# A change to a kernel

A Trainium2 kernel in Tile. Each change is traced through the code before it is run; then its result is given, and at the end why.

## The inputs

From the reference program:

~~~python
kernel_name = 'mk_conv_preact_d2_conv_nchw512_8a238e'
~~~

The reference program's inputs, by name, type and shape:

~~~text
x: float32 [8, 512, 32, 32]
L0_conv_cv1_w: float32 [512, 512, 1, 1]
L0_conv_cv1_bn: float32 [4, 512]
L0_conv_cv2_w: float32 [512, 1024, 1, 1]
L0_conv_cv2_bn: float32 [4, 512]
L0_conv_m_cv1_w: float32 [2, 256, 256, 3, 3]
L0_conv_m_cv1_bn: float32 [2, 4, 256]
L0_conv_m_qkv_w: float32 [2, 768, 256, 1, 1]
L0_conv_m_rw: float32 [2, 1, 4, 64, 1, 32]
L0_conv_m_rh: float32 [2, 1, 4, 64, 32, 1]
L0_conv_m_cv2_w: float32 [2, 256, 256, 1, 1]
L0_conv_m_cv2_bn: float32 [2, 4, 256]
L1_conv_conv: float32 [512, 512, 1, 1]
L1_conv_S: float32 [512, 16]
L1_conv_T: float32 [512, 16]
~~~

## The kernel

This version passes the check below. Lines that stand in the diff are not repeated here, as marked.

~~~python
from contextlib import ExitStack
import concourse.bass as bass
import concourse.tile as tile
from concourse import mybir
from concourse.bass import ts
# ... lines 6 to 15 stand in the diff
IT = 2
F = 32
HW = F * F
HALF = 512
NBLK = 2
# ... lines 21 to 42 stand in the diff
        return ps_t.tile([P, HALF], F32, tag="bank", name=name)
    def whole(ps):
# ... lines 45 to 85 stand in the diff
    nc.gpsimd.memset(gmat, 1.0 / 16.0)
# ... lines 87 to 97 stand in the diff
    nc.gpsimd.tensor_tensor(bn_s, bn_b, mhalf, ALU.pow)
    nc.vector.tensor_tensor(bn_s, bn_s, bn_sb[:, 0], ALU.mult)
    nc.vector.tensor_tensor(bn_b, bn_sb[:, 2], bn_s, ALU.mult)
# ... lines 101 to 296 stand in the diff
        nc.vector.tensor_copy(gi, gi_i)
        full = [P, 2 * CT, NG]
        sc = s_sb.rearrange("p a k g -> p (a k) g")
        cols = small.tile([P, 4, 2 * CT], F32, tag="cols", bufs=1, name="cols")
        top, rsum, gain, idx = (cols[:, j] for j in range(4))
        def wide(v):
            return v.unsqueeze(2).to_broadcast(full)
        e, oh, lower = scr[:, 1], scr[:, 2], scr[:, 3]
        nc.vector.tensor_reduce(top, sc, AX.X, ALU.max)
        nc.vector.tensor_tensor(e, sc, wide(top), ALU.subtract)
        nc.scalar.activation(e, e, AF.Exp)
        nc.vector.tensor_reduce(rsum, e, AX.X, ALU.add)
        nc.vector.reciprocal(rsum, rsum)
        nc.vector.tensor_tensor(e, e, wide(rsum), ALU.mult)
        nc.vector.tensor_reduce(gain, e, AX.X, ALU.max)
        nc.vector.tensor_tensor(oh, e, wide(gain), ALU.is_equal)
        nc.vector.tensor_tensor(oh, oh, gi, ALU.mult)
# ... lines 314 to 320 stand in the diff
                nc.tensor.transpose(ps[:NG, ts(k, P)], oh[:, CT * a + k], ident)
            nc.vector.tensor_copy(oht[:, a], ps[:NG])
# ... lines 323 to 334 stand in the diff
            terms.append((tri, oh[:, CT + k]))
# ... lines 336 to 396 stand in the diff
    from concourse.bass_utils import run_bass_kernel_spmd
    a = {k: np.asarray(v) for k, v in inputs.items()}
# ... lines 399 to 416 stand in the diff
        "conv": tiled(a["L1_conv_conv"][:, :, 0, 0]),
        "s": tiled(a["L1_conv_S"]),
        "t": tiled(a["L1_conv_T"]),
    }
    nc = bacc.Bacc("TRN2", target_bir_lowering=False, num_devices=1)
    given, args = {}, []
    for name, v in arrays.items():
        v = np.ascontiguousarray(v)
        given[f"in_{name}"] = v
        args.append(nc.dram_tensor(f"in_{name}", v.shape, mybir.dt.from_np(v.dtype), kind="ExternalInput").ap())
    args.append(nc.dram_tensor("out_0", (NB, 512, HW), F32, kind="ExternalOutput").ap())
    with tile.TileContext(nc) as tc:
        conv_preact_kernel(tc, *args)
    r = run_bass_kernel_spmd(nc, [given], core_ids=[0])
    return r.results[0]["out_0"].reshape(NB, 512, F, F)
~~~

## The check

Each version is built for the chip and then run in the instruction-level simulator with its race detector on. The run must end, and the outputs must be finite and agree with the reference within bounds. A version can fail by a data race, a semaphore race, a deadlock, NaN or inf, wrong values, a read of memory that it has not written, or a refusal by the build. The simulator fills memory that was never written with NaN and refuses most reads of bytes that still belong to an earlier tile. Tile gives a tile its slot at its first write; tiles of one tag take their slots in the order in which the code first writes them, while other ready work may be reordered; a deadlock over slots is found when the kernel is built. The race detector takes semaphore waits and drains, with what follows from them, as order. Queue order serves between TensorE's matmuls and transposes, except in the row-tile case below; on another engine it does not order a compute instruction's write after an earlier compute instruction's read, whatever the distance. It also counts as data races, when nothing orders them, two engines on one PSUM bank and 32-partition quadrant, reads included; two matmuls from different row tiles of one tiling mode into one bank and quadrant; and two Pool instructions in which different Q7 cores both read or both write the same 16 partitions, the cores being counted from each operand's start partition. A wait on an engine's compute instruction covers its earlier compute instructions. Most reads of SBUF or PSUM bytes last written under another tensor's name are refused, padding included.

## Change 1, to the kernel above

~~~diff
--- before.py
+++ after.py
@@ -6,10 +6,13 @@
 from concourse.masks import make_identity
 from concourse._compat import with_exitstack
 F32 = mybir.dt.float32
+F32R = mybir.dt.float32r
+BF16 = mybir.dt.bfloat16
 AF = mybir.ActivationFunctionType
 ALU = mybir.AluOpType
 AX = mybir.AxisListType
 PSUM = bass.MemoryType.PSUM
+DRAM = bass.MemoryType.DRAM
 P = 128
 NB = 8
 CT = 4
@@ -21,22 +24,33 @@
 HD = 64
 NG = 16
 QB = 256
+NJ = HW // P
+WT = F // 4
+PT = 6
+POINTS = (1, 2, 3, 4, 0, 5)
+RP = (F + 2) * WT
 BN_CV1, BN_CV2, BN_M1, BN_M2, BN_ALL = 0, 4, 8, 12, 16
+W_CV1, W_CV2, W_BLK = 0, 2, 6
+N_M1 = 9
+N_MID, N_LD, N_W, N_Y, N_CV, N_T = 26, 4, 4, 4, 6, 3
 @with_exitstack
-def conv_preact_kernel(ctx: ExitStack, tc: tile.TileContext, x, cv1, cv2, mcv1, qkv, mcv2, bn, rw, rh, conv, s_in, t_in, out):
+def conv_preact_kernel(ctx: ExitStack, tc: tile.TileContext, x, win, taps, bn, rw, rh, conv, s_in, t_in, out):
     nc = tc.nc
     const = ctx.enter_context(tc.tile_pool(name="const", bufs=1))
-    big = ctx.enter_context(tc.tile_pool(name="big", bufs=6))
-    mid = ctx.enter_context(tc.tile_pool(name="mid", bufs=4))
-    xpool = ctx.enter_context(tc.tile_pool(name="xpool", bufs=8))
+    pool = ctx.enter_context(tc.tile_pool(name="pool", bufs=1))
     small = ctx.enter_context(tc.tile_pool(name="small", bufs=2))
+    dram = ctx.enter_context(tc.tile_pool(name="dram", bufs=1, space=DRAM))
     ps_a = ctx.enter_context(tc.tile_pool(name="ps_a", bufs=2, space=PSUM))
     ps_t = ctx.enter_context(tc.tile_pool(name="ps_t", bufs=2, space=PSUM))
     ps_o = ctx.enter_context(tc.tile_pool(name="ps_o", bufs=2, space=PSUM))
-    def big_tile(name, shape=(P, 2, HW)):
-        return big.tile(list(shape), F32, tag="big", name=name)
-    def mid_tile(name, shape=(P, HW)):
-        return mid.tile(list(shape), F32, tag="mid", name=name)
+    def mid(name, shape=(P, HW), dt=F32):
+        return pool.tile(list(shape), dt, tag="mid", bufs=N_MID, name=name)
+    def ld(name, shape=(P, HW)):
+        return pool.tile(list(shape), F32, tag="ld", bufs=N_LD, name=name)
+    def half_parts(name):
+        return pool.tile([P, 2, HALF], F32R, tag="cv", bufs=N_CV, name=name)
+    def half_tile(name):
+        return pool.tile([P, HALF], F32, tag="t", bufs=N_T, name=name)
     def acc_tile(name):
         return ps_a.tile([P, 2, HALF], F32, tag="acc", name=name)
     def bank(name):
@@ -45,41 +59,42 @@
         return ps.rearrange("p h n -> p (h n)")
     def rows(ap):
         return ap.rearrange("p (r c) -> p r c", c=F)
+    def rounded(dst, src, eng):
+        if eng == "v":
+            nc.vector.tensor_copy(dst, src)
+        elif eng == "p":
+            nc.gpsimd.tensor_scalar(dst, src, 1.0, 1.0, ALU.mult, ALU.mult)
+        else:
+            nc.scalar.copy(dst, src)
+    def rest(dst, src, h, eng):
+        (nc.vector if eng == "v" else nc.gpsimd).tensor_tensor(dst, src, h, ALU.subtract)
+    def parts(name, src, hi="v", lo="v"):
+        h, l = mid(f"{name}_h", dt=F32R), mid(f"{name}_l", dt=F32R)
+        rounded(h, src, hi)
+        rest(l, src, h, lo)
+        return h, l
+    def split(p, src, hi="v", lo="v"):
+        rounded(p[:, 0], src, hi)
+        rest(p[:, 1], src, p[:, 0], lo)
     def load_x(n):
         tiles = []
         for k in range(CT):
-            t = xpool.tile([P, HW], F32, tag="x", name=f"x_{n}_{k}")
+            t = ld(f"x_{n}_{k}")
             nc.sync.dma_start(out=t, in_=x[n, ts(k, P), :])
             tiles.append(t)
         return tiles
-    xs = load_x(0)
+    xs0 = load_x(0)
     bn_sb = const.tile([P, 4, BN_ALL], F32, name="bn_sb")
     nc.scalar.dma_start(out=bn_sb, in_=bn)
-    w_cv1 = const.tile([P, CT, 512], F32, name="w_cv1")
-    nc.scalar.dma_start(out=w_cv1, in_=cv1)
     s_sb = const.tile([P, 2, CT, NG], F32, name="s_sb")
     nc.scalar.dma_start(out=s_sb[:, 0], in_=s_in)
     nc.scalar.dma_start(out=s_sb[:, 1], in_=t_in)
-    w_m1 = [const.tile([P, IT, 9, 256], F32, name=f"w_m1_{i}") for i in range(NBLK)]
-    w_qkv = [const.tile([P, IT, 768], F32, name=f"w_qkv_{i}") for i in range(NBLK)]
-    w_m2 = [const.tile([P, IT, 256], F32, name=f"w_m2_{i}") for i in range(NBLK)]
-    w_cv2 = const.tile([P, 2 * CT, 512], F32, name="w_cv2")
     rw_sb = const.tile([P, NBLK, IT, F], F32, name="rw_sb")
     rh_sb = const.tile([P, NBLK, IT, F], F32, name="rh_sb")
-    def load_weights():
-        nc.sync.dma_start(out=w_m1[0], in_=mcv1[0])
-        nc.scalar.dma_start(out=w_qkv[0], in_=qkv[0])
-        nc.scalar.dma_start(out=rw_sb, in_=rw)
-        nc.scalar.dma_start(out=rh_sb, in_=rh)
-        nc.scalar.dma_start(out=w_m2[0], in_=mcv2[0])
-        nc.sync.dma_start(out=w_m1[1], in_=mcv1[1])
-        nc.sync.dma_start(out=w_qkv[1], in_=qkv[1])
-        nc.sync.dma_start(out=w_m2[1], in_=mcv2[1])
-        nc.sync.dma_start(out=w_cv2, in_=cv2)
+    nc.scalar.dma_start(out=rw_sb, in_=rw)
+    nc.scalar.dma_start(out=rh_sb, in_=rh)
     ident = const.tile([P, P], F32, name="ident")
     make_identity(nc, ident)
-    ones = const.tile([P, P], F32, name="ones")
-    nc.gpsimd.memset(ones, 1.0)
     mhalf = const.tile([P, BN_ALL], F32, name="mhalf")
     nc.gpsimd.memset(mhalf, -0.5)
     gmat = const.tile([P, P], F32, name="gmat")
@@ -87,11 +102,6 @@
     g3 = gmat.rearrange("p (g e) -> p g e", e=16)
     nc.gpsimd.affine_select(out=g3, in_=g3, pattern=[[-16, 8], [0, 16]], compare_op=ALU.is_ge, fill=0.0, base=0, channel_multiplier=1)
     nc.gpsimd.affine_select(out=g3, in_=g3, pattern=[[16, 8], [0, 16]], compare_op=ALU.is_ge, fill=0.0, base=15, channel_multiplier=-1)
-    ypad = [const.tile([P, IT, F + 2, F + 2], F32, name=f"ypad{i}") for i in range(NBLK)]
-    for t in ypad:
-        nc.vector.memset(t, 0.0)
-    def inside(i, k):
-        return ypad[i][:, k, 1 : F + 1, 1 : F + 1]
     bn_s = const.tile([P, BN_ALL], F32, name="bn_s")
     bn_b = const.tile([P, BN_ALL], F32, name="bn_b")
     nc.vector.tensor_scalar_add(bn_b, bn_sb[:, 3], 1e-3)
@@ -101,196 +111,372 @@
     nc.vector.tensor_tensor(bn_b, bn_sb[:, 1], bn_b, ALU.subtract)
     def bn_silu(dst, src, col):
         nc.scalar.activation(dst, src, AF.Silu, bias=bn_b[:, col : col + 1], scale=bn_s[:, col : col + 1])
+    class Chunk:
+        def __init__(self, name):
+            self.name, self.uses = name, 0
+            self.d = dram.tile([P, 2, 1024], F32, name=f"wd_{name}")
+        def put(self, src, at=0, hi="a", lo="v"):
+            n = src.shape[-1]
+            h, l = mid(f"ph_{self.name}_{at}", (P, n), F32R), mid(f"pl_{self.name}_{at}", (P, n), F32R)
+            rounded(h, src, hi)
+            rest(l, src, h, lo)
+            nc.sync.dma_start(out=self.d[:, 0, at : at + n], in_=h.bitcast(F32))
+            nc.sync.dma_start(out=self.d[:, 1, at : at + n], in_=l.bitcast(F32))
+        def get(self):
+            self.uses += 1
+            t = pool.tile([P, 2, 1024], F32R, tag="w", bufs=N_W, name=f"w_{self.name}_{self.uses}")
+            nc.sync.dma_start(out=t.bitcast(F32), in_=self.d)
+            return t
+    def unit(chunk, u, m=P):
+        return chunk[:, 0, u * P : u * P + m], chunk[:, 1, u * P : u * P + m]
+    chunks = {}
+    def plain_weights(first, count, lo="v"):
+        for i in range(first, first + count):
+            t = ld(f"win_{i}")
+            nc.sync.dma_start(out=t, in_=win[i])
+            chunks[i] = Chunk(f"c{i}")
+            chunks[i].put(t, lo=lo)
+    m1 = [[Chunk(f"m1_{i}_{j}") for j in range(N_M1)] for i in range(NBLK)]
+    def conv3_weights(i):
+        e, v = nc.gpsimd, nc.vector
+        for co in range(IT):
+            for dy in range(3):
+                name = f"{i}_{co}_{dy}"
+                w = mid(f"tap_{name}", (P, 3, 256))
+                nc.sync.dma_start(out=w, in_=taps[i, co, dy])
+                u = mid(f"u_{name}", (P, 4, 256))
+                s = mid(f"us_{name}", (P, 4, 256))
+                h, l, hl = (mid(f"m1{j}_{name}", (P, 4, 256), F32R) for j in range(3))
+                e.tensor_tensor(s[:, 0], w[:, 0], w[:, 2], ALU.add)
+                v.scalar_tensor_tensor(s[:, 1], w[:, 0], 0.25, w[:, 2], ALU.mult, ALU.add)
+                v.tensor_tensor(u[:, 0], s[:, 0], w[:, 1], ALU.add)
+                v.tensor_tensor(u[:, 1], s[:, 0], w[:, 1], ALU.subtract)
+                v.scalar_tensor_tensor(u[:, 2], w[:, 1], 0.5, s[:, 1], ALU.mult, ALU.add)
+                v.scalar_tensor_tensor(u[:, 3], w[:, 1], -0.5, s[:, 1], ALU.mult, ALU.add)
+                v.tensor_scalar(s[:, 0:2], u[:, 0:2], -1.0 / 6.0, None, ALU.mult)
+                v.tensor_scalar(s[:, 2:4], u[:, 2:4], 1.0 / 6.0, None, ALU.mult)
+                e.tensor_scalar(u[:, 0], w[:, 0], 0.25, 1.0, ALU.mult, ALU.mult)
+                nc.scalar.copy(h, s)
+                nc.scalar.copy(hl[:, 0], u[:, 0])
+                nc.scalar.copy(hl[:, 1], w[:, 2])
+                v.tensor_tensor(l, s, h, ALU.subtract)
+                e.tensor_tensor(hl[:, 2], u[:, 0], hl[:, 0], ALU.subtract)
+                e.tensor_tensor(hl[:, 3], w[:, 2], hl[:, 1], ALU.subtract)
+                for p in range(PT):
+                    c, at = divmod(((co * PT + p) * 3 + dy) * 256, 1024)
+                    for j, t in enumerate((h, l)):
+                        src = t[:, p] if p < 4 else hl[:, p - 4 + 2 * j]
+                        nc.sync.dma_start(out=m1[i][c].d[:, j, at : at + 256], in_=src.bitcast(F32))
     class GroupNorm:
         def __init__(self, name, tiles):
             self.name, self.tiles = name, tiles
             self.mv = small.tile([P, CT, 2], F32, tag="mv", name=f"mv_{name}")
-        def stats(self, k):
-            st = small.tile([P, 2, 6], F32, tag="st", name=f"st_{self.name}_{k}")
-            for h in range(2):
-                nc.vector.bn_stats(st[:, h], self.tiles[k][:, ts(h, HALF)])
-            nc.vector.bn_aggr(self.mv[:, k], st.rearrange("p h s -> p (h s)"))
-        def mean(self):
+            self.st = small.tile([P, CT, 2, 6], F32, tag="st", name=f"st_{name}")
+        def stats(self, k, h):
+            nc.vector.bn_stats(self.st[:, k, h], self.tiles[k][:, ts(h, HALF)])
+            if h == 1:
+                nc.vector.bn_aggr(self.mv[:, k], self.st[:, k].rearrange("p h s -> p (h s)"))
+        def finish(self):
             ps = bank(f"gm_{self.name}")
             nc.tensor.matmul(ps[:, :CT], gmat, self.mv[:, :, 0], start=True, stop=True)
-            self.gm = small.tile([P, CT], F32, tag="gm", name=f"gms_{self.name}")
-            nc.vector.tensor_copy(self.gm, ps[:, :CT])
-            self.d = small.tile([P, CT], F32, tag="gd", name=f"gd_{self.name}")
-            nc.vector.tensor_tensor(self.d, self.mv[:, :, 0], self.gm, ALU.subtract)
-            nc.vector.tensor_tensor(self.d, self.d, self.d, ALU.mult)
-            nc.vector.tensor_tensor(self.d, self.d, self.mv[:, :, 1], ALU.add)
-        def var(self):
+            gm = small.tile([P, CT], F32, tag="gm", name=f"gms_{self.name}")
+            nc.vector.tensor_copy(gm, ps[:, :CT])
+            d = small.tile([P, CT], F32, tag="gd", name=f"gd_{self.name}")
+            nc.vector.tensor_tensor(d, self.mv[:, :, 0], gm, ALU.subtract)
+            nc.vector.tensor_tensor(d, d, d, ALU.mult)
+            nc.vector.tensor_tensor(d, d, self.mv[:, :, 1], ALU.add)
             ps = bank(f"gv_{self.name}")
-            nc.tensor.matmul(ps[:, :CT], gmat, self.d, start=True, stop=True)
+            nc.tensor.matmul(ps[:, :CT], gmat, d, start=True, stop=True)
             v = small.tile([P, CT], F32, tag="gv", name=f"gvs_{self.name}")
             nc.vector.tensor_scalar_add(v, ps[:, :CT], 1e-5)
             self.rstd = small.tile([P, CT], F32, tag="gr", name=f"gr_{self.name}")
             nc.gpsimd.tensor_tensor(self.rstd, v, mhalf[:, :CT], ALU.pow)
             self.off = small.tile([P, CT], F32, tag="go", name=f"go_{self.name}")
-            nc.vector.scalar_tensor_tensor(self.off, self.gm, -1.0, self.rstd, ALU.mult, ALU.mult)
-        def apply(self):
-            xn = [big_tile(f"xn_{self.name}_{j}") for j in range(2)]
-            for k in range(CT):
-                nc.vector.tensor_scalar(
-                    xn[k // 2][:, k % 2], self.tiles[k], self.rstd[:, k : k + 1], self.off[:, k : k + 1], ALU.mult, ALU.add
-                )
-            return xn
-    def accumulate(ps, terms):
-        for n, (w, rhs) in enumerate(terms):
-            for h in range(2):
-                moving = rhs(h)
-                dst = ps[:, h]
-                if len(moving.shape) == 3:
-                    dst = rows(dst)
-                nc.tensor.matmul(dst, w, moving, start=(n == 0), stop=(n == len(terms) - 1))
-    def flat(t):
-        return lambda h: t[:, ts(h, HALF)]
-    def window(i, k, dy, dx):
-        return lambda h: ypad[i][:, k, 16 * h + dy : 16 * h + dy + 16, dx : dx + F]
-    def conv1(n, xn, after=()):
-        y0 = big_tile(f"y0_{n}")
-        for co in range(CT):
-            ps = acc_tile(f"cv1_{n}_{co}")
-            accumulate(ps, [(w_cv1[:, k, ts(co, P)], flat(xn[k // 2][:, k % 2])) for k in range(CT)])
-            if co < IT:
-                bn_silu(y0[:, co], whole(ps), BN_CV1 + co)
-            else:
-                bn_silu(inside(0, co - IT), rows(whole(ps)), BN_CV1 + co)
-            if co < len(after):
-                after[co]()
-        return y0
-    def qk_step(name, q, k, hp, it):
-        pss = [acc_tile(f"lg_{name}_{h}") for h in range(2)]
-        for jh in range(2):
-            for h in range(2):
-                r = slice(HD * h, HD * h + HD)
-                nc.tensor.matmul(pss[h][:, jh], q[r, hp, ts(it, P)], k[r, hp, ts(jh, HALF)], start=True, stop=True)
-        res = []
+            nc.vector.scalar_tensor_tensor(self.off, gm, -1.0, self.rstd, ALU.mult, ALU.mult)
+        def apply(self, k, h):
+            name = f"xn_{self.name}_{k}_{h}"
+            t, p = half_tile(name), half_parts(f"{name}_p")
+            nc.gpsimd.tensor_scalar(
+                t, self.tiles[k][:, ts(h, HALF)], self.rstd[:, k : k + 1], self.off[:, k : k + 1], ALU.mult, ALU.add
+            )
+            split(p, t, hi="a")
+            return p
+    def accumulate(ps, terms, halves=(0, 1)):
+        for n, ((wh, wl), (xh, xl)) in enumerate(terms):
+            for j, (w, v) in enumerate(((wh, xh), (wh, xl), (wl, xh))):
+                for h in halves:
+                    nc.tensor.matmul(
+                        ps[:, h], w, v[:, ts(h, HALF)], start=(n + j == 0), stop=(n == len(terms) - 1 and j == 2)
+                    )
+    def transformed(name, y):
+        res = [[None, None] for _ in range(IT)]
+        f = [[None, None] for _ in range(IT)]
+        for c in range(IT):
+            yr = rows(y[c])
+            d = mid(f"d_{name}_{c}", (P, F, WT, 4))
+            df = d.rearrange("p r t k -> p r (t k)")
+            nc.vector.tensor_tensor(df[:, :, 1:31], yr[:, :, 2:32], yr[:, :, 0:30], ALU.subtract)
+            nc.gpsimd.tensor_scalar(df[:, :, 0:1], yr[:, :, 1:2], 1.0, 1.0, ALU.mult, ALU.mult)
+            nc.gpsimd.tensor_scalar(df[:, :, 31:32], yr[:, :, 30:31], -1.0, 1.0, ALU.mult, ALU.mult)
+            ab = mid(f"ab_{name}_{c}", (P, F, WT, 2))
+            y4 = yr.rearrange("p r (t k) -> p r t k", k=4)
+            nc.vector.scalar_tensor_tensor(ab, y4[:, :, :, 0:2], -3.0, d[:, :, :, 1:3], ALU.mult, ALU.add)
+            b, a = ab[:, :, :, 0], ab[:, :, :, 1]
+            d0, e, cc, g = (d[:, :, :, k] for k in range(4))
+            for half in range(2):
+                v = mid(f"v_{name}_{c}_{half}", (P, 3, F, WT))
+                if half == 0:
+                    nc.vector.tensor_tensor(v[:, 0], a, b, ALU.add)
+                    nc.vector.tensor_tensor(v[:, 1], a, b, ALU.subtract)
+                    nc.vector.scalar_tensor_tensor(v[:, 2], e, 2.0, cc, ALU.mult, ALU.add)
+                else:
+                    nc.vector.scalar_tensor_tensor(v[:, 0], e, -2.0, cc, ALU.mult, ALU.add)
+                    nc.vector.scalar_tensor_tensor(v[:, 1], d0, -4.0, cc, ALU.mult, ALU.add)
+                    nc.vector.scalar_tensor_tensor(v[:, 2], e, -4.0, g, ALU.mult, ALU.add)
+                f[c][half] = v.rearrange("p j r t -> p j (r t)")
+        for half in range(2):
+            for c in range(IT):
+                h, l = (mid(f"v{s}_{name}_{c}_{half}", (P, 3, RP), F32R) for s in "hl")
+                for t in (h, l):
+                    edge = t.rearrange("p j (r t) -> p j r t", t=WT)[:, :, 0 : F + 2 : F + 1]
+                    nc.gpsimd.memset(edge.bitcast(F32), 0.0)
+                src, inner = f[c][half], slice(WT, WT + F * WT)
+                rounded(h[:, :, inner], src, "p")
+                rest(l[:, :, inner], src, h[:, :, inner], "v")
+                res[c][half] = (h, l)
+        return res
+    def conv3(name, i, v):
+        ws, z = {}, []
+        for co in range(IT):
+            acc = acc_tile(f"m1_{name}_{co}")
+            last = bank(f"m1b_{name}_{co}")
+            a4 = whole(acc).rearrange("p (j n) -> p j n", n=QB)
+            l2 = last.rearrange("p (j n) -> p j n", n=QB)
+            for j in range(PT):
+                dst = a4[:, j] if j < 4 else l2[:, j - 4]
+                for dy in range(3):
+                    for c in range(IT):
+                        u = ((co * PT + j) * 3 + dy) * IT + c
+                        if u // 8 not in ws:
+                            ws[u // 8] = m1[i][u // 8].get()
+                        wh, wl = unit(ws[u // 8], u % 8)
+                        vh, vl = v[c][j // 3]
+                        for n, (w, m) in enumerate(((wh, vh), (wh, vl), (wl, vh))):
+                            nc.tensor.matmul(
+                                dst, w, m[:, j % 3, dy * WT : dy * WT + QB],
+                                start=(dy + c + n == 0), stop=(dy == 2 and c == IT - 1 and n == 2),
+                            )
+            cp = mid(f"cp_{name}_{co}", (P, 2, QB))
+            nc.scalar.copy(cp, a4[:, 1:4:2])
+            st = mid(f"st_{name}_{co}", (P, 2, 2, QB))
+            nc.vector.tensor_tensor(st[:, 0], a4[:, 0:4:2], cp, ALU.add)
+            nc.vector.tensor_tensor(st[:, 1], a4[:, 0:4:2], cp, ALU.subtract)
+            s, u, t, w = st[:, 0, 0], st[:, 0, 1], st[:, 1, 0], st[:, 1, 1]
+            zp = mid(f"zp_{name}_{co}", (P, QB, 4))
+            tm = mid(f"tm_{name}_{co}", (P, 2, QB))
+            nc.vector.tensor_tensor(tm[:, 0], l2[:, 0], s, ALU.add)
+            nc.vector.scalar_tensor_tensor(tm[:, 1], w, 8.0, t, ALU.mult, ALU.add)
+            nc.vector.scalar_tensor_tensor(zp[:, :, 1], w, 2.0, t, ALU.mult, ALU.add)
+            nc.vector.scalar_tensor_tensor(zp[:, :, 2], u, 4.0, s, ALU.mult, ALU.add)
+            nc.vector.tensor_tensor(zp[:, :, 0], tm[:, 0], u, ALU.add)
+            nc.vector.tensor_tensor(zp[:, :, 3], l2[:, 1], tm[:, 1], ALU.add)
+            zf = mid(f"z_{name}_{co}")
+            bn_silu(zf, zp.rearrange("p n k -> p (n k)"), BN_M1 + IT * i + co)
+            z.append(parts(f"z_{name}_{co}", zf))
+        return z
+    def projections(name, i, z):
+        wq = chunks[W_BLK + 2 * i].get()
+        wv = chunks[W_BLK + 2 * i + 1].get()
+        lo, hi = slice(0, HD), slice(HD, P)
+        qk = []
+        for hp in range(IT):
+            kf = mid(f"kf_{name}_{hp}")
+            nc.gpsimd.tensor_tensor(
+                rows(kf),
+                rw_sb[:, i, hp].unsqueeze(1).to_broadcast([P, F, F]),
+                rh_sb[:, i, hp].unsqueeze(2).to_broadcast([P, F, F]),
+                ALU.add,
+            )
+            ps = acc_tile(f"q_{name}_{hp}")
+            accumulate(ps, [(unit(wq, 4 * hp + c), z[c]) for c in range(IT)])
+            q = [mid(f"q_{name}_{hp}_{h}", dt=F32R) for h in range(2)]
+            pf = whole(ps)
+            nc.scalar.mul(q[0][lo], pf[lo], HD**-0.5)
+            nc.scalar.mul(q[1][hi], pf[hi], HD**-0.5)
+            nc.vector.scalar_tensor_tensor(q[0][hi], pf[lo], HD**-0.5, q[0][lo], ALU.mult, ALU.subtract)
+            nc.vector.scalar_tensor_tensor(q[1][lo], pf[hi], HD**-0.5, q[1][hi], ALU.mult, ALU.subtract)
+            ps = acc_tile(f"k_{name}_{hp}")
+            accumulate(ps, [(unit(wq, 4 * hp + 2 + c), z[c]) for c in range(IT)])
+            nc.vector.tensor_tensor(kf, whole(ps), kf, ALU.add)
+            kh = mid(f"kh_{name}_{hp}", dt=F32R)
+            rounded(kh, kf, "v")
+            kx = [mid(f"kx_{name}_{hp}_{h}", dt=F32R) for h in range(2)]
+            rest(kx[0][lo], kf[lo], kh[lo], "v")
+            rest(kx[1][hi], kf[hi], kh[hi], "v")
+            nc.vector.tensor_copy(kx[0][hi], kh[lo])
+            nc.scalar.copy(kx[1][lo], kh[hi])
+            qk.append((q, kh, kx))
+        vt = []
+        for j4 in range(2):
+            ps = acc_tile(f"v_{name}_{j4}")
+            for j in range(4):
+                dst = ps[:, j // 2, ts(j % 2, 256)]
+                n = 0
+                for c in range(IT):
+                    wh, wl = unit(wv, 2 * c, 256)
+                    zh, zl = (t[:, ts(4 * j4 + j, P)] for t in z[c])
+                    for a, b in ((zh, wh), (zh, wl), (zl, wh)):
+                        nc.tensor.matmul(dst, a, b, start=(n == 0), stop=(n == 5))
+                        n += 1
+            t = mid(f"vt_{name}_{j4}", (P, 4, 256))
+            (nc.vector.tensor_copy if j4 == 0 else nc.scalar.copy)(t.rearrange("p j c -> p (j c)"), whole(ps))
+            vt.append(t)
+        return qk, vt, wv
+    def logits(name, qk, it):
+        q, kh, kx = qk
+        es = []
+        den = small.tile([P, 2], F32, tag="den", bufs=4, name=f"den_{name}")
         for h in range(2):
+            r = slice(HD * h, HD * h + HD)
+            ps = acc_tile(f"lg_{name}_{h}")
+            for jh in range(2):
+                nc.tensor.matmul(ps[:, jh], q[h][:, ts(it, P)], kx[h][:, ts(jh, HALF)], start=True, stop=False)
+            for jh in range(2):
+                nc.tensor.matmul(ps[:, jh], q[h][r, ts(it, P)], kh[r, ts(jh, HALF)], start=False, stop=True)
             nmax = small.tile([P, 1], F32, tag="nmax", bufs=4, name=f"nm_{name}_{h}")
-            nc.vector.tensor_reduce(nmax, whole(pss[h]), AX.X, ALU.max, negate=True)
-            e = mid_tile(f"e_{name}_{h}")
-            den = small.tile([P, 1], F32, tag="den", bufs=4, name=f"den_{name}_{h}")
-            nc.scalar.activation(e, whole(pss[h]), AF.Exp, bias=nmax, accum_out=den)
-            rden = small.tile([P, 1], F32, tag="rden", bufs=4, name=f"rden_{name}_{h}")
-            nc.vector.reciprocal(rden, den)
-            diag = small.tile([P, P], F32, tag="diag", bufs=4, name=f"diag_{name}_{h}")
-            nc.gpsimd.tensor_scalar(diag, ident, rden, 1.0, ALU.mult, ALU.mult)
-            res.append((e, diag))
-        return res
-    def attention(name, q, k, vt):
-        state = {}
-        def finish(hp, it, res):
+            nc.vector.tensor_reduce(nmax, whole(ps), AX.X, ALU.max, negate=True)
+            e = mid(f"e_{name}_{h}")
+            nc.scalar.activation(e, whole(ps), AF.Exp, bias=nmax, accum_out=den[:, h : h + 1])
+            es.append(e)
+        rden = small.tile([P, 2], F32, tag="rden", bufs=4, name=f"rden_{name}")
+        nc.vector.reciprocal(rden, den)
+        rd = small.tile([P, 2, HD], F32, tag="rd", bufs=3, name=f"rd_{name}")
+        nc.gpsimd.tensor_scalar(rd, rden.unsqueeze(2).to_broadcast([P, 2, HD]), 1.0, 1.0, ALU.mult, ALU.mult)
+        return es, rd
+    def attention(name, qks, vt):
+        state, res = {}, []
+        def finish(hp, it, es, rd):
             iq, i2 = divmod(it, QB // P)
-            unit = f"{name}_{hp}_{iq}"
+            u = f"{name}_{hp}_{iq}"
+            if it == 0:
+                res.append([mid(f"o{s}_{name}_{hp}", dt=F32R) for s in "hl"])
             if i2 == 0:
-                state["et"] = [big_tile(f"et_{unit}_{h}", (P, HW // P, QB)) for h in range(2)]
-                state["po"] = ps_o.tile([P, 2, QB], F32, tag="po", name=f"po_{unit}")
+                state["et"] = [[mid(f"et_{u}_{h}_{g}", (P, 4, QB)) for g in range(2)] for h in range(2)]
+                state["po"] = ps_o.tile([P, 2, QB], F32, tag="po", name=f"po_{u}")
             et, po = state["et"], state["po"]
             for h in range(2):
-                e, diag = res[h]
                 for g in range(2):
-                    pt = bank(f"pt_{unit}_{i2}_{h}_{g}").rearrange("p (j i) -> p j i", i=P)
+                    pt = bank(f"pt_{u}_{i2}_{h}_{g}").rearrange("p (j i) -> p j i", i=P)
                     for j in range(4):
-                        nc.tensor.transpose(pt[:, j], e[:, ts(4 * g + j, P)], ident)
-                    dst = et[h][:, 4 * g : 4 * g + 4, ts(i2, P)]
+                        nc.tensor.transpose(pt[:, j], es[h][:, ts(4 * g + j, P)], ident)
+                    dst = et[h][g][:, :, ts(i2, P)]
                     if g == 0:
                         nc.vector.tensor_copy(dst, pt)
                     else:
                         nc.scalar.copy(dst, pt)
-            for h in range(2):
-                nc.tensor.matmul(po[HD * h : HD * h + HD, 1, ts(i2, P)], ones[:, :HD], res[h][1], start=True, stop=True)
+            nc.tensor.transpose(po[:, 1, ts(i2, P)], rd.rearrange("p h d -> p (h d)"), ident)
             if i2 < QB // P - 1:
                 return
-            for j in range(HW // P):
+            for j in range(NJ):
                 for h in range(2):
                     c0 = P * hp + HD * h
                     nc.tensor.matmul(
-                        po[HD * h : HD * h + HD, 0], vt[:, j, c0 : c0 + HD], et[h][:, j], start=(j == 0), stop=(j == HW // P - 1)
+                        po[HD * h : HD * h + HD, 0], vt[j // 4][:, j % 4, c0 : c0 + HD], et[h][j // 4][:, j % 4],
+                        start=(j == 0), stop=(j == NJ - 1),
                     )
-            rb = small.tile([P, QB], F32, tag="rb", name=f"rb_{unit}")
+            rb = small.tile([P, QB], F32, tag="rb", name=f"rb_{u}")
             nc.scalar.copy(rb, po[:, 1])
-            nc.vector.tensor_tensor(q[:, hp, ts(iq, QB)], po[:, 0], rb, ALU.mult)
+            o = small.tile([P, QB], F32, tag="o", name=f"o_{u}")
+            nc.vector.tensor_tensor(o, po[:, 0], rb, ALU.mult)
+            oh, ol = (t[:, ts(iq, QB)] for t in res[hp])
+            rounded(oh, o, "p")
+            rest(ol, o, oh, "p")
         before = None
         for hp in range(IT):
-            for it in range(HW // P):
-                res = qk_step(f"{name}_{hp}_{it}", q, k, hp, it)
+            for it in range(NJ):
+                got = logits(f"{name}_{hp}_{it}", qks[hp], it)
                 if before:
                     finish(*before)
-                before = (hp, it, res)
+                before = (hp, it, *got)
         finish(*before)
-    def block(n, i, after=()):
-        name = f"{n}_{i}"
-        z = big_tile(f"z_{name}")
-        k = big_tile(f"k_{name}")
-        for hp in range(IT):
-            nc.gpsimd.tensor_tensor(
-                rows(k[:, hp]),
-                rw_sb[:, i, hp].unsqueeze(1).to_broadcast([P, F, F]),
-                rh_sb[:, i, hp].unsqueeze(2).to_broadcast([P, F, F]),
-                ALU.add,
-            )
+        return res
+    def block_end(n, wv, o, y):
+        ps = [acc_tile(f"m2_{n}_0_{co}") for co in range(IT)]
+        for h in range(2):
+            for co in range(IT):
+                accumulate(ps[co], [(unit(wv, 4 + IT * co + c), o[c]) for c in range(IT)], halves=(h,))
+        res = y_tiles(f"y2_{n}")
         for co in range(IT):
-            ps = acc_tile(f"m1_{name}_{co}")
-            accumulate(
-                ps, [(w_m1[i][:, c, t, ts(co, P)], window(i, c, t // 3, t % 3)) for c in range(IT) for t in range(9)]
-            )
-            bn_silu(z[:, co], whole(ps), BN_M1 + IT * i + co)
-            if co < len(after):
-                after[co]()
-        q = big_tile(f"q_{name}")
-        for hp in range(IT):
-            for sel in range(2):
-                ps = acc_tile(f"qk_{name}_{hp}_{sel}")
-                accumulate(ps, [(w_qkv[i][:, c, ts(IT * sel + hp, P)], flat(z[:, c])) for c in range(IT)])
-                if sel == 0:
-                    nc.scalar.mul(q[:, hp], whole(ps), HD**-0.5)
-                else:
-                    nc.vector.tensor_tensor(k[:, hp], whole(ps), k[:, hp], ALU.add)
-        vt = big_tile(f"vt_{name}", (P, HW // P, 256))
-        for j4 in range(2):
-            ps = acc_tile(f"v_{name}_{j4}")
-            for j in range(4):
-                for c in range(IT):
+            t = mid(f"m2s_{n}_0_{co}")
+            bn_silu(t, whole(ps[co]), BN_M2 + co)
+            nc.vector.tensor_tensor(res[co], y[co], t, ALU.add)
+        return res
+    def outer(name, ws, moving, count, h):
+        ps = [acc_tile(f"{name}_{h}_{j}") for j in range(2)]
+        w = None
+        for k in range(count):
+            if k % 2 == 0:
+                w = ws[k // 2].get()
+            p = moving(k, h)
+            for co in range(CT):
+                wh, wl = unit(w, 4 * (k % 2) + co)
+                for j, (a, b) in enumerate(((wh, p[:, 0]), (wh, p[:, 1]), (wl, p[:, 0]))):
                     nc.tensor.matmul(
-                        ps[:, j // 2, ts(j % 2, 256)],
-                        z[:, c, ts(4 * j4 + j, P)],
-                        w_qkv[i][:, c, 512:768],
-                        start=(c == 0),
-                        stop=(c == IT - 1),
+                        ps[co // 2][:, co % 2], a, b, start=(k + j == 0), stop=(k == count - 1 and j == 2)
                     )
-            dst = vt[:, 4 * j4 : 4 * j4 + 4].rearrange("p j c -> p (j c)")
-            if j4 == 0:
-                nc.vector.tensor_copy(dst, whole(ps))
+        return [ps[co // 2][:, co % 2] for co in range(CT)]
+    spilled = {}
+    def spill(p, n, k, h):
+        d = dram.tile([P, 2, HALF], F32, tag=f"sp{k}{h}", bufs=2, name=f"sp_{n}_{k}_{h}")
+        nc.sync.dma_start(out=d, in_=p.bitcast(F32))
+        spilled[n, k, h] = d
+    def conv1(n, gn, y1, h):
+        ps = outer(f"cv1_{n}", [chunks[W_CV1 + j] for j in range(2)], gn.apply, CT, h)
+        for co in (2, 3, 0, 1):
+            t = y1[co - 2][:, ts(h, HALF)] if co >= 2 else half_tile(f"y0_{n}_{co}_{h}")
+            bn_silu(t, ps[co], BN_CV1 + co)
+            p = half_parts(f"y_{n}_{co}_{h}")
+            split(p, t, hi="p")
+            spill(p, n, co, h)
+    def y_tiles(name):
+        return [pool.tile([P, HW], F32, tag="y", bufs=N_Y, name=f"{name}_{c}") for c in range(IT)]
+    def conv2(n, wv, o, y2, tiles, gn):
+        ws = [chunks[W_CV2 + j] for j in (3, 2, 0, 1)]
+        def moving(k, h):
+            name = f"c2_{n}_{k}_{h}"
+            p = half_parts(name)
+            if k < 2:
+                split(p, y3[k, h], hi="a")
+            elif k < 4:
+                split(p, y2[k - 2][:, ts(h, HALF)], hi="p")
             else:
-                nc.scalar.copy(dst, whole(ps))
-        attention(name, q, k, vt)
-        y = None if i < NBLK - 1 else big_tile(f"y3_{n}")
-        for co in range(IT):
-            ps = acc_tile(f"m2_{name}_{co}")
-            accumulate(ps, [(w_m2[i][:, c, ts(co, P)], flat(q[:, c])) for c in range(IT)])
-            t = mid_tile(f"m2s_{name}_{co}")
-            bn_silu(t, whole(ps), BN_M2 + IT * i + co)
-            dst = inside(i + 1, co) if y is None else rows(y[:, co])
-            nc.vector.tensor_tensor(dst, inside(i, co), rows(t), ALU.add)
-        return y
-    def conv2(n, tiles, y0, y3, gn):
-        for co in range(CT):
-            ps = acc_tile(f"cv2_{n}_{co}")
-            terms = [(w_cv2[:, c, ts(co, P)], flat(y0[:, c])) for c in range(IT)]
-            for i in range(NBLK):
-                terms += [(w_cv2[:, IT * (i + 1) + c, ts(co, P)], window(i, c, 1, 1)) for c in range(IT)]
-            terms += [(w_cv2[:, IT * 3 + c, ts(co, P)], flat(y3[:, c])) for c in range(IT)]
-            accumulate(ps, terms)
-            t = mid_tile(f"cv2s_{n}_{co}")
-            bn_silu(t, whole(ps), BN_CV2 + co)
-            nc.vector.tensor_tensor(tiles[co], tiles[co], t, ALU.add)
-            gn.stats(co)
-    w_l1 = const.tile([P, CT, 512], F32, name="w_l1")
+                nc.sync.dma_start(out=p.bitcast(F32), in_=spilled.pop((n, k - 4, h)))
+            return p
+        y3 = {}
+        ps = [acc_tile(f"m2_{n}_1_{co}") for co in range(IT)]
+        for h in range(2):
+            for co in range(IT):
+                accumulate(ps[co], [(unit(wv, 4 + IT * co + c), o[c]) for c in range(IT)], halves=(h,))
+        for h in range(2):
+            for co in range(IT):
+                t = y3[co, h] = half_tile(f"y3_{n}_{co}_{h}")
+                bn_silu(t, ps[co][:, h], BN_M2 + IT + co)
+                nc.vector.tensor_tensor(t, t, y2[co][:, ts(h, HALF)], ALU.add)
+        for h in range(2):
+            ps = outer(f"cv2_{n}", ws, moving, 2 * CT, h)
+            for co in range(CT):
+                t = half_tile(f"cv2s_{n}_{co}_{h}")
+                bn_silu(t, ps[co], BN_CV2 + co)
+                x = tiles[co][:, ts(h, HALF)]
+                nc.vector.tensor_tensor(x, x, t, ALU.add)
+                gn.stats(co, h)
+    w_l1 = [Chunk(f"l1_{j}") for j in range(2)]
     def last_weights():
-        weff = big_tile("weff", (P, CT, 512))
-        nc.sync.dma_start(out=weff, in_=conv)
-        scr = mid_tile("scr", (P, 8, 2 * CT, NG))
+        weffs = [mid(f"weff_{k}", (P, 2, HALF)) for k in range(2)]
+        weff = [weffs[k // 2][:, k % 2] for k in range(CT)]
+        for j in range(2):
+            nc.sync.dma_start(out=weffs[j], in_=conv[:, 2 * j : 2 * j + 2])
+        scr = mid("scr", (P, 8, 2 * CT, NG))
         gi = scr[:, 0]
         gi_i = scr[:, 7].bitcast(mybir.dt.int32)
         nc.gpsimd.iota(gi_i, pattern=[[0, 2 * CT], [1, NG]], base=-NG, channel_multiplier=0)
@@ -314,7 +500,7 @@
         nc.vector.tensor_reduce(idx, oh, AX.X, ALU.min)
         nc.vector.tensor_tensor(oh, gi, wide(idx), ALU.is_equal)
         nc.vector.tensor_tensor(lower, gi, wide(idx), ALU.is_gt)
-        oht = mid_tile("oht", (NG, 2, HALF))
+        oht = mid("oht", (NG, 2, HALF))
         for a in range(2):
             ps = bank(f"oht_{a}")
             for k in range(CT):
@@ -323,12 +509,14 @@
         for k in range(CT):
             ps = bank(f"mask_{k}")
             nc.tensor.matmul(ps, oht[:, 1, ts(k, P)], oht[:, 0], start=True, stop=True)
-            nc.vector.scalar_tensor_tensor(weff[:, k], weff[:, k], gain[:, CT + k : CT + k + 1], ps, ALU.mult, ALU.mult)
-        tri = small.tile([P, P], F32, tag="diag", bufs=4, name="tri")
+            nc.vector.scalar_tensor_tensor(weff[k], weff[k], gain[:, CT + k : CT + k + 1], ps, ALU.mult, ALU.mult)
+        one = mid("one", (P, 2, P))
+        ones, tri = one[:, 0], one[:, 1]
+        nc.gpsimd.memset(ones, 1.0)
         nc.gpsimd.affine_select(
             out=tri, in_=ones, pattern=[[1, P]], compare_op=ALU.is_gt, fill=0.0, base=0, channel_multiplier=-1
         )
-        rank = small.tile([P, CT], F32, tag="rank", bufs=1, name="rank")
+        rank = small.tile([P, 2, CT], F32, tag="rank", bufs=1, name="rank")
         for k in range(CT):
             ps = bank(f"rank_{k}")
             terms = [(ones, lower[:, CT + c]) for c in range(CT)] + [(ones, oh[:, CT + c]) for c in range(k)]
@@ -336,61 +524,102 @@
             for n, (w, rhs) in enumerate(terms):
                 nc.tensor.matmul(ps[:, :NG], w, rhs, start=(n == 0), stop=(n == len(terms) - 1))
             nc.vector.tensor_tensor(e[:, k], ps[:, :NG], oh[:, CT + k], ALU.mult)
-        nc.vector.tensor_reduce(rank, e[:, :CT], AX.X, ALU.add)
-        io = mid_tile("io", (P, 2, HALF))
+        nc.vector.tensor_reduce(rank[:, 0], e[:, :CT], AX.X, ALU.add)
+        rkr = mid("rk", (P, 2, HALF))
+        rk, row = rkr[:, 0].rearrange("p (k m) -> p k m", k=CT), rkr[:, 1]
+        ps = bank("rkt")
+        for k in range(CT):
+            nc.gpsimd.tensor_scalar(rk[:, k], rank[:, 0, k : k + 1].to_broadcast([P, P]), 1.0, 1.0, ALU.mult, ALU.mult)
+            nc.tensor.transpose(ps[:, ts(k, P)], rk[:, k], ident)
+        nc.vector.tensor_copy(row, ps)
+        io = mid("io", (P, 2, HALF))
         io_i = io[:, 1].bitcast(mybir.dt.int32)
         nc.gpsimd.iota(io_i, pattern=[[1, HALF]], base=0, channel_multiplier=0)
         nc.vector.tensor_copy(io[:, 0], io_i)
-        perm = big_tile("perm", (P, CT, 512))
-        for k in range(CT):
-            nc.vector.tensor_scalar(perm[:, k], io[:, 0], rank[:, k : k + 1], None, ALU.is_equal)
-        w1 = big_tile("w1", (P, CT, 512))
-        for o in range(CT):
-            ps = bank(f"w1_{o}")
+        pi = small.tile([P, CT], F32, tag="pi", bufs=1, name="pi")
+        pi_i = small.tile([P, CT], mybir.dt.int32, tag="pi_i", bufs=1, name="pi_i")
+        nc.gpsimd.iota(pi_i, pattern=[[P, CT]], base=0, channel_multiplier=1)
+        nc.vector.tensor_copy(pi, pi_i)
+        pts = [mid(f"pt_{k}", (P, 2, HALF)) for k in range(2)]
+        pt = [pts[k // 2][:, k % 2] for k in range(CT)]
+        for k in range(CT):
+            nc.vector.tensor_scalar(pt[k], row, pi[:, k : k + 1], None, ALU.is_equal)
+        for m in range(CT):
+            ps = bank(f"r2_{m}")
             for k in range(CT):
-                nc.tensor.matmul(ps, perm[:, k, ts(o, P)], weff[:, k], start=(k == 0), stop=(k == CT - 1))
-            nc.vector.tensor_copy(w1[:, o], ps)
+                nc.tensor.matmul(ps[:, :1], pt[k][:, ts(m, P)], rank[:, 0, k : k + 1], start=(k == 0), stop=(k == CT - 1))
+            nc.vector.tensor_copy(rank[:, 1, m : m + 1], ps[:, :1])
+        wp = [mid(f"wp_{k}", (P, 2, HALF), F32R) for k in range(CT)]
+        for k in range(CT):
+            split(wp[k], weff[k])
+        perms = [mid(f"perm_{k}", (P, 2, HALF), F32R) for k in range(2)]
+        perm = [perms[k // 2][:, k % 2] for k in range(CT)]
+        for k in range(CT):
+            nc.vector.tensor_scalar(perm[k], io[:, 0], rank[:, 1, k : k + 1], None, ALU.is_equal)
         for i in range(CT):
             ps = bank(f"w2_{i}")
             for k in range(CT):
-                nc.tensor.matmul(ps, w1[:, k, ts(i, P)], perm[:, k], start=(k == 0), stop=(k == CT - 1))
-            nc.vector.tensor_scalar(w_l1[:, i], ps, gain[:, i : i + 1], None, ALU.mult)
+                for j in range(2):
+                    nc.tensor.matmul(
+                        ps, wp[k][:, j, ts(i, P)], perm[k], start=(k + j == 0), stop=(k == CT - 1 and j == 1)
+                    )
+            wl = mid(f"wl_{i}", (P, HALF))
+            nc.vector.tensor_scalar(wl, ps, gain[:, i : i + 1], None, ALU.mult)
+            w_l1[i // 2].put(wl, (i % 2) * HALF)
     def last_conv(n, tiles, gn):
-        xn = gn.apply()
-        for co in range(CT):
-            ps = acc_tile(f"l1_{n}_{co}")
-            accumulate(ps, [(w_l1[:, k, ts(co, P)], flat(xn[k // 2][:, k % 2])) for k in range(CT)])
-            nc.vector.tensor_tensor(tiles[co], whole(ps), tiles[co], ALU.add)
-            nc.sync.dma_start(out=out[n, ts(co, P), :], in_=tiles[co])
-    gn0 = GroupNorm("a0", xs)
-    for k in range(CT):
-        gn0.stats(k)
-    gn0.mean()
-    gn0.var()
-    load_weights()
-    y0 = conv1(0, gn0.apply())
-    last_weights()
+        for h in range(2):
+            ps = outer(f"l1_{n}", w_l1, gn.apply, CT, h)
+            for co in range(CT):
+                x = tiles[co][:, ts(h, HALF)]
+                nc.vector.tensor_tensor(x, ps[co], x, ALU.add)
+                nc.sync.dma_start(out=out[n, ts(co, P), ts(h, HALF)], in_=x)
+    def norm_of(n, xs):
+        gn = GroupNorm(f"a{n}", xs)
+        for k in range(CT):
+            for h in range(2):
+                gn.stats(k, h)
+        gn.finish()
+        return gn
+    plain_weights(W_CV1, 2)
+    gn = norm_of(0, xs0)
+    y1 = y_tiles("y1_0")
+    for h in range(2):
+        conv1(0, gn, y1, h)
+    conv3_weights(0)
+    plain_weights(W_BLK, 2)
+    v = transformed("0_0", y1)
+    conv3_weights(1)
+    plain_weights(W_BLK + 2, 2)
+    plain_weights(W_CV2, 4)
+    pending = None
     for n in range(NB):
-        last = n == NB - 1
-        nxt = None if last else load_x(n + 1)
-        block(n, 0)
-        if last:
-            y3 = block(n, 1)
-        else:
-            gn0 = GroupNorm(f"a{n + 1}", nxt)
-            for k in range(CT):
-                gn0.stats(k)
-            y3 = block(n, 1, after=(gn0.mean, gn0.var))
-            xn = gn0.apply()
-        gn1 = GroupNorm(f"b{n}", xs)
-        conv2(n, xs, y0, y3, gn1)
-        if last:
-            gn1.mean()
-            gn1.var()
-        else:
-            y0 = conv1(n + 1, xn, after=(lambda: None, gn1.mean, gn1.var))
-        last_conv(n, xs, gn1)
-        xs = nxt
+        z = conv3(f"{n}_0", 0, v)
+        if pending:
+            last_conv(*pending)
+        qk, vt, wv = projections(f"{n}_0", 0, z)
+        if n < NB - 1:
+            gn = norm_of(n + 1, load_x(n + 1))
+        o = attention(f"{n}_0", qk, vt)
+        y2 = block_end(n, wv, o, y1)
+        v = transformed(f"{n}_1", y2)
+        if n < NB - 1:
+            y1 = y_tiles(f"y1_{n + 1}")
+            conv1(n + 1, gn, y1, 0)
+        z = conv3(f"{n}_1", 1, v)
+        if n < NB - 1:
+            conv1(n + 1, gn, y1, 1)
+        qk, vt, wv = projections(f"{n}_1", 1, z)
+        o = attention(f"{n}_1", qk, vt)
+        if n == 0:
+            last_weights()
+        xs = load_x(n)
+        gn2 = GroupNorm(f"b{n}", xs)
+        conv2(n, wv, o, y2, xs, gn2)
+        if n < NB - 1:
+            v = transformed(f"{n + 1}_0", y1)
+        gn2.finish()
+        pending = (n, xs, gn2)
+    last_conv(*pending)
 def kernel(**inputs):
     import numpy as np
     import concourse.bacc as bacc
@@ -399,18 +628,31 @@
     def tiled(w):
         w = w.reshape(*w.shape[:-2], -1, P, w.shape[-1])
         return np.swapaxes(w, -3, -2)
+    def units(w):
+        o, i = w.shape
+        return w.reshape(o // P, P, i // P, P).transpose(0, 3, 2, 1)
     def bn_cols(p):
         return p.reshape(4, -1, P).transpose(2, 0, 1)
-    m1, m2 = a["L0_conv_m_cv1_bn"], a["L0_conv_m_cv2_bn"]
-    bns = [a["L0_conv_cv1_bn"], a["L0_conv_cv2_bn"], *m1, *m2]
-    taps = a["L0_conv_m_cv1_w"].reshape(NBLK, 256, IT, P, 9).transpose(0, 3, 2, 4, 1)
+    bm1, bm2 = a["L0_conv_m_cv1_bn"], a["L0_conv_m_cv2_bn"]
+    bns = [a["L0_conv_cv1_bn"], a["L0_conv_cv2_bn"], *bm1, *bm2]
+    def by_inputs(w):
+        o, i = w.shape
+        return list(w.T.reshape(i // 256, 2, P, o).transpose(0, 2, 1, 3))
+    win = by_inputs(a["L0_conv_cv1_w"][:, :, 0, 0]) + by_inputs(a["L0_conv_cv2_w"][:, :, 0, 0])
+    for i in range(NBLK):
+        qkv = a["L0_conv_m_qkv_w"][i, :, :, 0, 0]
+        uq = units(qkv[:512])
+        win.append(np.stack([uq[0], uq[2], uq[1], uq[3]], 1))
+        wv = qkv[512:].T.reshape(IT, P, 256).transpose(1, 0, 2).reshape(P, 512)
+        um = units(a["L0_conv_m_cv2_w"][i, :, :, 0, 0]).transpose(1, 0, 2, 3).reshape(P, 512)
+        win.append(np.concatenate([wv, um], 1))
+    win = np.stack([w.reshape(P, 1024) for w in win])
+    w3 = a["L0_conv_m_cv1_w"].reshape(NBLK, IT, P, IT, P, 3, 3)
+    taps = w3.transpose(0, 1, 5, 4, 6, 3, 2).reshape(NBLK, IT, 3, P, 3, 256)
     arrays = {
         "x": a["x"].reshape(NB, 512, HW),
-        "cv1": tiled(a["L0_conv_cv1_w"][:, :, 0, 0].T),
-        "cv2": tiled(a["L0_conv_cv2_w"][:, :, 0, 0].T),
-        "mcv1": taps,
-        "qkv": tiled(a["L0_conv_m_qkv_w"][:, :, :, 0, 0].transpose(0, 2, 1)),
-        "mcv2": tiled(a["L0_conv_m_cv2_w"][:, :, :, 0, 0].transpose(0, 2, 1)),
+        "win": win,
+        "taps": taps,
         "bn": np.concatenate([bn_cols(p) for p in bns], axis=2),
         "rw": a["L0_conv_m_rw"].reshape(NBLK, IT, P, F).transpose(2, 0, 1, 3),
         "rh": a["L0_conv_m_rh"].reshape(NBLK, IT, P, F).transpose(2, 0, 1, 3),
~~~

### Trace

1. The diff, in order.
   - Header: adds F32R, DRAM and the constants `N_MID, N_LD, N_W, N_Y, N_CV, N_T = 26, 4, 4, 4, 6, 3`.
   - Pools: `big`, `mid` and `xpool` go. One `pool` has tags mid, ld, cv, t, w and y; a DRAM pool is added. PSUM pools stay.
   - Helpers: `rounded`, `rest`, `parts` and `split` make F32R high and low parts. `load_x` now uses tag `ld`.
   - Weights: resident tiles go. `Chunk.put`/`get` spill through DRAM; `plain_weights` stages through `ld`; `conv3_weights` builds transformed taps.
   - GroupNorm: `finish`, and `apply` per tile and half.
   - Convolutions: `transformed`, `conv3`, `outer`, `conv1` with `spill`, `conv2`.
   - Attention: `logits` uses 128-row and 64-row matmuls; `rd` is transposed into `po`.
   - `last_weights`: permuted by a second rank and put into chunks.
   - Driver: new order. Host: `win`, `taps`.

2. SBUF space, bytes per partition.
   - mid 26*4096 = 106496, ld 16384, w 4*8192 = 32768, y 16384, cv 6*4096 = 24576, t 3*2048 = 6144: sum 202752.
   - const: 256 + 512*5 + 64*3 = 3008.
   - small, with narrow tiles padded to 32 bytes: mv 64, st 384, five GroupNorm tags 320, den/nmax/rden 384, rd 1536, rb and o 4096, cols 128, rank/pi/pi_i 96 = 7008.
   - Total 212768. The Trainium skill's SBUF page gives about 208 KiB usable, 212992. It fits, with few bytes to spare.
   - PSUM: acc 2*2 banks, bank 2, po 2: eight.

3. Does `dram.tile(..., name=f"wd_{name}")` with bufs=1 and no tag make all chunks share one slot? The old kernel kept `w_m1_0` and `w_m1_1` in a bufs=1 pool by name alone, both live. Names give each its own tag. Spill tags `sp{k}{h}` have bufs=2, and `conv1(n+1)` precedes `conv2(n)`: two live.

4. Is the 3x3 transform right? With `df[x] = y[x+1]-y[x-1]`, slots k=0..3 are d2-d0, d3-d1, d4-d2, d5-d3. `ab` gives b = d3-4d1 and a = d4-4d2, so a+b, a-b, 2e+cc, -2e+cc, -4d0+cc and -4e+g are rows 1, 2, 3, 4, 0, 5. The taps are stored in that order, as `p < 4` from s and then hl. The inverse yields m0+s+u, t+2w, s+4u, t+8w+m5. Window `dy * WT + QB` reaches at most 272 = RP. Values agree.

5. Accumulation bits. In `conv3` two groups share each bank, but `start=(dy + c + n == 0)` of the next follows the last product of the previous, so a cleared bit hurts no unfinished sum. In `outer` each co has its own bank. In `logits`, the 128-row matmuls open each bank and the 64-row ones add; h=0 and h=1 have different tiles. No conflict is visible.

6. Does `y3` overfill tag t? Four `half_tile`s are written before `outer`, with three slots. `y3[0,0]` is last read by `split` in `moving(0, 0)`, which needs only a cv slot and no matmul. That ready work may run ahead and free the slot for `y3[1,1]`. No cycle here.

7. mid liveness. Attention at hp=0 holds ten q/k tiles, two vt, four e, four et, two o: 22. `last_weights` holds about 18 plus four o. Tag y: y1 two, y2 two. All within the limits.

8. Tag ld at the start. `xs0 = load_x(0)` calls `t = ld(f"x_{n}_{k}")` for k = 0..3, and the DMA writes each. N_LD is 4, so x_0_0 to x_0_3 fill every slot. The next ld tile is in `plain_weights(W_CV1, 2)`: `t = ld(f"win_{i}")` then `nc.sync.dma_start(out=t, in_=win[i])`. The question: can an x tile be released before win_0 is loaded?

9. Readers of x_0_0: `gn.stats(0, 0)`, `gn.stats(0, 1)`, then `gn.apply(0, 0)` and `gn.apply(0, 1)`. The statistics depend only on x, `gmat` and `mhalf` and can run ahead. `apply(0, 0)` writes t tile xn_a0_0_0, `split` moves it to cv, and t frees again. The four h=0 applications use four of six cv slots and finish without weights.
   The last reader, `apply(0, 1)`, writes t tile xn_a0_0_1. It belongs to `conv1(0, gn, y1, 1)`, after all of `conv1(0, gn, y1, 0)`.

10. Order of first writes in tag t:
    - xn_a0_0_0, xn_a0_1_0, xn_a0_2_0, xn_a0_3_0;
    - y0_0_0_0, y0_0_1_0, from `half_tile(f"y0_{n}_{co}_{h}")` for co 0 and 1;
    - xn_a0_0_1, xn_a0_1_1, ...

    Tiles of one tag are first written in code order, so xn_a0_0_1 must follow y0_0_0_0. That tile is written by `bn_silu(t, ps[co], ...)`, whose ps comes from `outer` with `w = ws[k // 2].get()`. `get` DMAs `self.d` of chunk c0, filled only by `chunks[i].put(t, lo=lo)` from win_0.

11. The loop closes. win_0 waits for an ld slot; the first possible, x_0_0, waits for `apply(0, 1)`; that waits for its turn in tag t behind y0_0_0_0; that waits for the h=0 matmuls; those wait for chunk c0; that waits for win_0. Could another slot free first? x_0_1 to x_0_3 each need `apply(k, 1)`, later still in tag t. Reordering cannot help, because the tag's order is fixed.

12. Later ld use: in the loop, `load_x(n + 1)` comes after `last_conv(*pending)`, and `load_x(n)` after both conv1 halves, so the loads alternate cleanly. The later `plain_weights` calls follow `conv1(0, ..., 1)`, when the x slots are free. Only the first call is caught.

13. Weighing: space, arithmetic and PSUM groups close on paper. The four-slot ld tag, filled by xs0 while the first weights need a fifth tile, is a cycle on every schedule, met during slot assignment at build. The forecast is a deadlock over slots. A smaller doubt is the narrow margin.

Verdict before the run: it deadlocks (chance of passing: 7 in 100).

### Result

The version deadlocked.

~~~text
DeadlockException: Deadlock detected!
Tile win_0_130 (needed by I-131, InstDMACopy from kernel.py::136) is waiting for a slot of tag 'ld' of pool 'pool' (bufs=4); all of that tag's slots are held by x_0_0_75, x_0_1_77, x_0_2_79, x_0_3_81.
If the tiles on a line above must be live at the same time, raise bufs= for their tag or give some of them another tag.
  line 670, in kernel: with tile.TileContext(nc) as tc:
~~~

## Trying a fix

Step 11 already found this cycle: `win_0_130` waits in tag 'ld' (bufs=4) while `x_0_0_75`, `x_0_1_77`, `x_0_2_79` and `x_0_3_81` hold every slot. The two staging tiles must come first; another slot would not fit the few spare bytes of step 2.

~~~diff
--- before.py
+++ after.py
@@ -84,5 +84,4 @@
             tiles.append(t)
         return tiles
-    xs0 = load_x(0)
     bn_sb = const.tile([P, 4, BN_ALL], F32, name="bn_sb")
     nc.scalar.dma_start(out=bn_sb, in_=bn)
@@ -582,4 +581,5 @@
         return gn
     plain_weights(W_CV1, 2)
+    xs0 = load_x(0)
     gn = norm_of(0, xs0)
     y1 = y_tiles("y1_0")
~~~

`win_0` and `win_1` take two ld slots first, and their `put` calls need only free mid tiles. Their release lets `x_0_2` and `x_0_3` in, so chunks c0 and c1 no longer depend on `apply`. No space is added. Later ld uses keep their order. The remaining risk is a fault the early deadlock hid, such as the mixed 128-row and 64-row matmuls in `logits` or another tag's limit. Chance of passing: 77 in 100.

The patched version passed the check.

The run confirms that loading the two staging tiles first breaks the cycle; the patched version was not run on a chip. It cures the fault and keeps the change whole. What it gives up: `x_0_2` and `x_0_3` now wait for the splits of `win_0` and `win_1`. "must come first" is too strong: `plain_weights` could stage through `mid`, whose 26 slots have the same size.

## Why change 1 failed

The deciding rule is that tiles of one tag are first written in code order. The check states it, and it holds in tag `t` as in `ld`, so no reordering of ready work can free an x slot early. Before the change, weights sat in `const` tiles and x in `xpool` with `bufs=8`, so a weight load took no x slot.

On a chip. The build stops while the instructions are being ordered, so no program exists and nothing reaches a chip.

The trace in hindsight. The forecast was right, and steps 8 to 11 decided it. The space sum of 212768 bytes and the 22 live mid tiles in attention recount the same. The patched version keeps all tag counts and tile sizes, so its pass settles the doubts of steps 2, 6 and 7: the space fits, and neither `y3` with three `t` slots nor the mid load closes a cycle. Step 3's chunks in a bufs=1 pool are settled too.

To carry over. When a change stages data through a tag that already holds other tiles, count the tiles live at that first load. If they fill the slots, follow each holder's last reader, through the data it needs and the first-write order of the tags it writes, to see whether every one of them needs the very data being loaded.
